# A change to a kernel

A Trainium2 kernel in raw Bass. Each change is traced through the code before it is run; then its result is given, and at the end why.

## The inputs

From the reference program:

~~~python
kernel_name = 'mk_gnn_resnorm_d1_gnn_r8_9b1783'
~~~

The reference program's inputs, by name, type and shape:

~~~text
x: float32 [6250, 256]
src: int32 [106250]
dst: int32 [106250]
edge_weight1: float32 [106250, 1]
L0_gnn_Wq: float32 [256, 256]
L0_gnn_Wk: float32 [256, 256]
L0_gnn_Wv: float32 [256, 256]
L0_gnn_Wp: float32 [256, 256]
L0_gnn_bp: float32 [256]
L0_gnn_ln1_g: float32 [256]
L0_gnn_ln1_b: float32 [256]
L0_gnn_ln2_g: float32 [256]
L0_gnn_ln2_b: float32 [256]
L0_gnn_W1: float32 [256, 1024]
L0_gnn_b1: float32 [1024]
L0_gnn_W2: float32 [1024, 256]
L0_gnn_b2: float32 [256]
~~~

## The kernel

This version passes the check below. Parts that the changes do not touch are left out, as marked.

~~~python
import numpy as np
import concourse.bass as bass
from concourse import mybir
from concourse.alu_op_type import AluOpType as ALU
from contextlib import ExitStack
f32, i32, bf16 = mybir.dt.float32, mybir.dt.int32, mybir.dt.bfloat16
ACT = mybir.ActivationFunctionType
AX = mybir.AxisListType
P = 128
N, DIM, H, HD = 6250, 256, 8, 32
E = 106250
FFN = 4 * DIM
EPS = 1e-5
NT = 125
T_TILES = N // NT
E_TILES = -(-E // P)
STEPS = E_TILES + T_TILES - 1
BLK = 8
BLOCKS = STEPS // BLK
RING = 3
CT = 7
TAB = CT * P
HC = HD + 1
XC = H * HC
KVC = DIM + XC
# ... lines 26 to 34 left out
def tables_and_projections(nc, dram, sbuf):
    q_parts, t_acc = sbuf["q_parts"], sbuf["t_acc"]
    with ExitStack() as ctx:
        def sb(name, shape, dt):
            return ctx.enter_context(nc.sbuf_tensor("a_" + name, shape, dt))
        def pb(name, shape, dt):
            return ctx.enter_context(nc.psum_tensor("a_" + name, shape, dt))
        def sem(name):
            return ctx.enter_context(nc.semaphore(name))
# ... lines 44 to 52 left out
        ident = sb("ident", [P, P], f32)
# ... lines 54 to 61 left out
        turn = sb("turn", [P, T_TILES - 1], f32)
# ... lines 63 to 67 left out
        dst_i = sb("dst_i", [P, CT, P], i32)
        src_i = sb("src_i", [P, CT, P], i32)
        bias_g = sb("bias_g", [P, CT, P], f32)
        loc = sb("loc", [P, CT, P], f32)
        src_f = sb("src_f", [P, CT, P], f32)
# ... lines 73 to 80 stand in the diff
        fl_t = sb("fl_t", [P, 2, CT], f32)
        guard = sb("guard", [1, P], f32)
        idx_t = sb("idx_t", [P, CT, P], i32)
# ... lines 84 to 87 left out
        sp_go = sem("sp_go")
# ... lines 89 to 94 left out
        consts = sem("consts")
# ... lines 96 to 108 left out
        tabs_stored = sem("tabs_stored")
        block = ctx.enter_context(nc.Block())
        @block.gpsimd
        def _(pool):
            nc.gpsimd.iota(steps_i[:], pattern=[[P, CT]], base=0, channel_multiplier=1).then_inc(consts, 1)
            nc.gpsimd.iota(tid_i[:], pattern=[[1, T_TILES - 1]], base=1, channel_multiplier=0).then_inc(consts, 1)
            nc.gpsimd.memset(ones[:], 1.0).then_inc(consts, 1)
            nc.gpsimd.memset(guard[:], -7.0 * SENT).then_inc(consts, 1)
            nc.gpsimd.memset(ident[:], 0.0).then_inc(consts, 1)
            pool.wait_ge(consts, 5)
            nc.gpsimd.affine_select(out=ident[:], in_=ident[:], compare_op=ALU.not_equal, fill=1.0, base=0,
                                    pattern=[[-1, P]], channel_multiplier=1).then_inc(consts, 1)
            nc.gpsimd.memset(kvst[:], 1.0).then_inc(consts, 1)
            pool.wait_ge(edge_ready, 1)
            for c in range(CT):
                for dst, table in ((dst_i, "dst"), (src_i, "src"), (bias_g, "bias")):
                    nc.gpsimd.indirect_dma_start(
                        out=dst[:, c, :], out_offset=None, in_=dram[table],
                        in_offset=bass.IndirectOffsetOnAxis(ap=edge_i[:, c:c + 1], axis=0)).then_inc(rows_in, 16)
            nc.gpsimd.memset(t_acc[:], 0.0).then_inc(consts, 1)
            pool.wait_ge(loc_ready, 1)
            pool.dma_start(dram["loc"][1:TAB + 1, :].rearrange("(c p) e -> p c e", p=P), loc[:]).then_inc(loc_out, 16)
            pool.dma_start(dram["loc"][0:1, :], guard[:]).then_inc(loc_out, 16)
            pool.dma_start(dram["loc"][TAB + 1:TAB + 2, :], guard[:]).then_inc(loc_out, 16)
            pool.wait_ge(loc_out, 48)
            pool.dma_start(before[:], dram["loc"][0:TAB, P - 1:P].rearrange("(c p) o -> p (c o)", p=P),
                           allow_slow_non_contiguous=True).then_inc(near_in, 16)
            pool.dma_start(after[:], dram["loc"][2:TAB + 2, 0:1].rearrange("(c p) o -> p (c o)", p=P),
# ... lines 137 to 150 stand in the diff
                         allow_slow_non_contiguous=True).then_inc(last_in, 16)
            for h, name in enumerate(("Wk", "Wv")):
                sp.dma_start(wkv[:, :, h * DIM:(h + 1) * DIM],
# ... lines 154 to 156 left out
            def load_chunk(n, chunk):
                sp.dma_start(xc[:, n], xt[:, :, bass.ds(chunk * (CH * NT), XW)]).then_inc(x_in[n], 16)
            load_chunk(0, 0)
            load_chunk(1, 1)
            def store(tile, r, n):
                sp.wait_ge(kv_out, 2 * tile + 6)
                sp.sem_inc(sp_go, 1)
                sp.dma_start(dram["kv"][bass.ds(tile * NT, NT), :], kvst[0:NT, r, :]).then_inc(kv_stored[r], 16)
            with sp.Fori(0, CHUNKS // 2) as k:
                for n in range(2):
# ... lines 167 to 169 left out
                    sp.sem_inc(sp_go, 1)
                    load_chunk(n, 2 * k + n + 2)
            with sp.Fori(0, CHUNKS // 2 - 1) as k:
                for n in range(2):
                    sp.wait_ge(x_used, 2 * k + n + 1 + CHUNKS)
                    sp.sem_inc(sp_go, 1)
# ... lines 176 to 179 left out
        def _(pe):
# ... lines 181 to 185 left out
            with pe.Fori(0, CHUNKS // 2) as k:
                for n in range(2):
                    pe.wait_ge(x_in[n], 16 * k + 16)
                    for i in range(CH):
                        m = 5 * n + i
                        pe.wait_ge(kv_out, 20 * k + 2 * m + 2)
                        for c in range(2):
                            last = nc.tensor.matmul(kv_ps[m % 2][0:NT, :], xc[:, n, c, NT * i:NT * i + NT],
                                                    wkv[:, c, :], start=(c == 0), stop=(c == 1))
                        last.then_inc(kv_made, 1)
                    pe.drain().then_inc(x_used, 1)
            with pe.Fori(0, CHUNKS // 2) as k:
                for n in range(2):
                    pe.wait_ge(x_in[n], 16 * k + 16 + 16 * (CHUNKS // 2))
                    for i in range(CH):
                        m = 5 * n + i
                        pe.wait_ge(q_dve, 30 * k + 3 * m + 1)
                        for c in range(2):
                            last = nc.tensor.matmul(q_ps[m % 2][:, 0:DIM], xc[:, n, c, NT * i:NT * i + P],
                                                    wq[:, c, :], start=(c == 0), stop=(c == 1))
                        last.then_inc(q_made, 1)
                    pe.drain().then_inc(x_used, 1)
            pe.wait_ge(tabs_ready, 1)
            for c in range(CT):
                for n, src in enumerate((src_f, bias_g)):
                    if c > 0:
                        pe.wait_ge(tab_copied, 2 * c - 1 + n)
                    nc.tensor.transpose(tab_ps[n][:, 0:P], src[:, c, :], ident[:]).then_inc(tab_turned, 1)
        @block.scalar
        def _(act):
            act.sem_inc(kv_out, 4)
            act.wait_ge(consts, 7)
            with act.Fori(0, CHUNKS // 2) as k:
                for m in range(10):
# ... lines 220 to 225 left out
                    nc.scalar.activation(kvst[0:NT, r, 0:DIM], kv_ps[m % 2][0:NT, 0:DIM], ACT.Copy).then_inc(kv_out, 1)
                    nc.scalar.activation(
                        kvst[0:NT, r, DIM:KVC].rearrange("p (h c) -> p h c", c=HC)[:, :, 0:HD],
                        kv_ps[m % 2][0:NT, DIM:2 * DIM].rearrange("p (h c) -> p h c", c=HD), ACT.Copy).then_inc(kv_out, 1)
            with act.Fori(0, CHUNKS // 2) as k:
                for m in range(10):
                    act.wait_ge(q_made, 10 * k + m + 1)
                    nc.scalar.activation(q_parts[:, bass.ds(10 * k + m, 1), 0:DIM],
                                         q_ps[m % 2][:, 0:DIM], ACT.Copy).then_inc(q_hi, 1)
            for c in range(CT):
                for n, dst in enumerate((idx_t, bias_t)):
                    act.wait_ge(tab_turned, 2 * c + n + 1)
                    nc.scalar.activation(dst[:, c, :], tab_ps[n][:, 0:P], ACT.Copy).then_inc(tab_copied, 1)
# ... lines 239 to 243 left out
        def _(dve):
            done = [0]
            def step(ins):
                done[0] += 1
# ... lines 248 to 253 stand in the diff
            step(V.tensor_scalar(bound[:], tid_f[:], float(NT), None, ALU.mult))
            dve.wait_ge(last_in, 16)
            step(V.tensor_copy(last_f[:], last_i[:]))
            grid = [P, CT, T_TILES - 1]
            V.tensor_tensor(cmp[:], last_f[:].unsqueeze(2).to_broadcast(grid), bound[:].unsqueeze(1).to_broadcast(grid),
# ... lines 259 to 275 left out
            step(V.tensor_tensor(loc[:], loc[:], first_node[:].unsqueeze(2).to_broadcast(cube), ALU.subtract))
            dve.sem_inc(loc_ready, 1)
            step(V.memset(nq_s[:], 0.0))
            step(V.tensor_tensor(nq_s[:, :, 1:P], loc[:, :, 1:P], loc[:, :, 0:P - 1], ALU.not_equal))
            step(V.tensor_scalar(nq_s[:, :, 1:P], nq_s[:, :, 1:P], -BIG, None, ALU.mult))
# ... lines 281 to 287 stand in the diff
                step(V.tensor_scalar(fl_t[:, 0], loc[:, :, at], 0.0, None, ALU.is_ge))
                step(V.tensor_scalar(fl_t[:, 1], loc[:, :, at], NT - 1.0, None, ALU.is_le))
                step(V.tensor_tensor(flag[:, n], flag[:, n], fl_t[:, 0], ALU.mult))
                step(V.tensor_tensor(flag[:, n], flag[:, n], fl_t[:, 1], ALU.mult))
            step(V.tensor_tensor(flag[:, 2], loc[:, :, 0], loc[:, :, P - 1], ALU.is_equal))
            step(V.tensor_tensor(flag[:, 3], loc[:, :, 0], first_node[:], ALU.add))
            for at, n, to in ((P - 1, 1, ROW_LAST), (0, 0, ROW_FIRST)):
                step(V.tensor_tensor(wrk[0][:], loc[:], loc[:, :, at:at + 1].to_broadcast(cube), ALU.is_equal))
                step(V.tensor_tensor(wrk[0][:], wrk[0][:], flag[:, n].unsqueeze(2).to_broadcast(cube), ALU.mult))
# ... lines 297 to 303 stand in the diff
                for m in range(10):
                    n = m % 2
                    part = [q_parts[:, bass.ds(10 * k + m, 1), g * DIM:(g + 1) * DIM] for g in range(3)]
                    dve.wait_ge(q_hi, 10 * k + m + 1)
                    V.tensor_tensor(q_rest[:, n:n + 1, :], q_ps[n][:, 0:DIM].unsqueeze(1), part[0], ALU.subtract).then_inc(q_dve, 1)
# ... lines 309 to 311 left out
                    V.tensor_tensor(part[2], q_rest[:, n:n + 1, :], part[1], ALU.subtract).then_inc(q_dve, 1)
def edge_loop(nc, dram, sbuf):
    q_parts, t_acc = sbuf["q_parts"], sbuf["t_acc"]
    with ExitStack() as ctx:
        def sb(name, shape, dt):
            return ctx.enter_context(nc.sbuf_tensor("b_" + name, shape, dt))
        def pb(name, shape, dt):
            return ctx.enter_context(nc.psum_tensor("b_" + name, shape, dt))
        def sem(name):
            return ctx.enter_context(nc.semaphore(name))
# ... lines 322 to 328 stand in the diff
        lanes = sb("lanes", [P, BLK, XC], f32)
        flat = lanes[:].rearrange("p s c -> p (s c)")
        L = BLK * H
# ... lines 332 to 355 stand in the diff
        tiles_in = [sem(f"tiles_in{n}") for n in range(RING)]
        nq_in = [sem(f"nq_in{n}") for n in range(RING)]
        mod_in = sem("mod_in")
        gathered = [sem(f"gathered{n}") for n in range(RING)]
        kv_free = sem("kv_free")
        pool_go = sem("pool_go")
# ... lines 362 to 368 stand in the diff
        score_ready = sem("score_ready")
        score_turned = sem("score_turned")
        fwd_done = sem("fwd_done")
        max_ready = sem("max_ready")
# ... lines 373 to 381 stand in the diff
        cut_copied = sem("cut_copied")
        cut_stored = [sem(f"cut_stored{n}") for n in range(2)]
        max_stored = sem("max_stored")
        block = ctx.enter_context(nc.Block())
# ... lines 386 to 398 stand in the diff
                pool.wait_ge(kv_free, b + 1)
                pool.sem_inc(pool_go, 1)
                for j in range(BLK):
                    nc.gpsimd.indirect_dma_start(
                        out=kv[:, q * BLK + j, :], out_offset=None, in_=dram["kv"],
                        in_offset=bass.IndirectOffsetOnAxis(ap=idx[:, q, j:j + 1], axis=0)).then_inc(gathered[q], 16)
# ... lines 405 to 410 left out
        def _(sp):
            def load_idx(b, turn, q):
                sp.wait_ge(gathered[q], BLK * 16 * turn)
# ... lines 414 to 423 stand in the diff
                sp.wait_ge(score_ready, free)
                sp.sem_inc(sp_go, 1)
                sp.dma_start(bias[:, q, :], dram["bias_t"][:, bass.ds(b * BLK, BLK)]).then_inc(bias_in[q], 16)
                sp.wait_ge(max_ready, free)
# ... lines 428 to 441 stand in the diff
                sp.sem_inc(sp_go, 1)
# ... lines 443 to 457 stand in the diff
            with sp.Fori(0, TURNS) as k:
                for q in range(RING):
                    slot(RING * k + q, k, q)
# ... lines 461 to 472 stand in the diff
                return nc.values_load_multi_w_load_instructions(
                    tiles[0:1, q, :], engines=[PE], min_val=0, max_val=T_TILES - 1,
# ... lines 475 to 481 stand in the diff
                        last = nc.tensor.matmul(
                            q_ps[pair % 2][:, j % 2, :], pick_t[:, q, j * P:(j + 1) * P],
                            q_parts[:, bass.ds(tile[j], 1), part * DIM:(part + 1) * DIM],
                            start=(part == 0), stop=(part == 2))
                last.then_inc(q_ready, 1)
            def turn_score(b, q):
# ... lines 488 to 518 stand in the diff
                pick_q(0, 0, pair, tile)
# ... lines 520 to 535 stand in the diff
                    act.wait_ge(acc_done, BLK * b + j + 1)
# ... lines 537 to 559 stand in the diff
                V.tensor_tensor(prod[:, pair % 2], kv[:, q * BLK + 2 * pair:q * BLK + 2 * pair + 2, 0:DIM],
                                q_ps[pair % 2][:], ALU.mult).then_inc(prod_done, 1)
            def reduce(b, q, pair):
                dve.wait_ge(prod_done, 4 * b + pair + 1 + 2)
# ... lines 564 to 566 left out
            def finish_score(b, turn, q):
                dve.wait_ge(bias_in[q], 16 * turn + 16)
                dve.wait_ge(reduced, 4 * b + 4 + 2)
                s = score[:, q, :].rearrange("p (s h) -> p s h", h=H)
# ... lines 571 to 584 stand in the diff
                V.tensor_tensor_scan(seg_max[:, ::-1], nq[q][:, 1:NQ][:, ::-1], fwd[:, ::-1], -BIG,
                                     ALU.add, ALU.max).then_inc(max_ready, 1)
                if more:
                    dve.wait_ge(gathered[q1], BLK * 16 * t1 + BLK * 16)
# ... lines 589 to 592 left out
                V.tensor_tensor(diff[:], score[:, q, :], max_e, ALU.subtract).then_inc(diff_ready, 1)
                if more:
                    multiply(b + 1, q1, 2)
                    reduce(b + 1, q1, 1)
# ... lines 597 to 604 stand in the diff
                tile = nc.values_load_multi_w_load_instructions(
# ... lines 606 to 616 stand in the diff
                    dve.wait_ge(acc_done, BLK * b + j)
# ... lines 618 to 633 stand in the diff
                reduce(0, 0, pair)
# ... lines 635 to 643 stand in the diff
        def sb(name, shape, dt):
            return ctx.enter_context(nc.sbuf_tensor("m_" + name, shape, dt))
        def pb(name, shape, dt):
            return ctx.enter_context(nc.psum_tensor("m_" + name, shape, dt))
        def sem(name):
            return ctx.enter_context(nc.semaphore("m_" + name))
        rows = [P] * (CT - 1) + [STEPS - P * (CT - 1)]
        first = sb("first", [P, CT, XC], f32)
        last = sb("last", [P, CT, XC], f32)
# ... lines 653 to 670 left out
        ends = sb("ends", [P, CT], f32)
        at_i = sb("at_i", [P, CT], i32)
        sel = sb("sel", [H, XC], f32)
        ident = sb("ident", [P, P], f32)
# ... lines 675 to 677 left out
        consts = sem("consts")
# ... lines 679 to 700 left out
        def _(pool):
# ... lines 702 to 705 left out
            nc.gpsimd.memset(ident[:], 0.0).then_inc(consts, 1)
            nc.gpsimd.memset(sel[:], 1.0).then_inc(consts, 1)
            nc.gpsimd.iota(spare_i[:], pattern=[[P, CT]], base=N, channel_multiplier=1).then_inc(consts, 1)
            pool.wait_ge(consts, 10)
            nc.gpsimd.affine_select(out=ident[:], in_=ident[:], compare_op=ALU.not_equal, fill=1.0, base=0,
                                    pattern=[[-1, P]], channel_multiplier=1).then_inc(consts, 1)
            nc.gpsimd.affine_select(out=sel[:], in_=sel[:], compare_op=ALU.is_ge, fill=0.0, base=0,
                                    pattern=[[1, XC]], channel_multiplier=-HC).then_inc(consts, 1)
            pool.wait_ge(consts, 12)
            nc.gpsimd.affine_select(out=sel[:], in_=sel[:], compare_op=ALU.is_ge, fill=0.0, base=HC - 1,
                                    pattern=[[-1, XC]], channel_multiplier=HC).then_inc(consts, 1)
# ... lines 717 to 724 left out
        def _(sp):
            sp.wait_ge(consts, 5)
            full = P * (CT - 1)
            for n in range(2):
                sp.dma_start(maxes[:, n, 0:CT - 1, :], dram["cut_max"][n, 0:full * H]
                             .rearrange("(c p h) -> p c h", p=P, h=H)).then_inc(loaded, 16)
                sp.dma_start(maxes[0:rows[-1], n, CT - 1, :], dram["cut_max"][n, full * H:]
                             .rearrange("(p h) -> p h", h=H)).then_inc(loaded, 16)
            for n, f in enumerate((0, 2)):
                sp.dma_start(flag_row[:, n], dram["flag"][f:f + 1, :].to_broadcast([H, TAB])).then_inc(loaded, 16)
# ... lines 735 to 797 left out
        def _(dve):
            V = nc.vector
            done = [0]
            def step(ins):
                done[0] += 1
                ins.then_inc(made, 1)
                dve.wait_ge(made, done[0])
# ... lines 805 to 834 left out
            def scale(buf, n):
# ... lines 836 to 854 left out
def node_loop(nc, dram, out):
    with ExitStack() as ctx:
        def sb(name, shape, dt):
            return ctx.enter_context(nc.sbuf_tensor("n_" + name, shape, dt))
        def pb(name, shape, dt):
            return ctx.enter_context(nc.psum_tensor("n_" + name, shape, dt))
        def sem(name):
            return ctx.enter_context(nc.semaphore("n_" + name))
        R = 4
# ... lines 864 to 869 left out
        ident = sb("ident", [P, P], f32)
# ... lines 871 to 894 left out
        consts = sem("consts")
# ... lines 896 to 900 left out
        sp_go = sem("sp_go")
# ... lines 902 to 920 left out
        TURNS = (T_TILES - 3) // R
# ... lines 922 to 928 left out
        def _(sp):
# ... lines 930 to 941 left out
            def slot(t, r):
                if not isinstance(t, int) or t + 5 < T_TILES:
                    load(t + 5, (r + 1) % R)
                sp.wait_ge(res_ready, t + 1 + 2)
                sp.sem_inc(sp_go, 1)
                sp.dma_start(out[bass.ds(t * NT, NT), :], res[:, r % 2]).then_inc(res_stored[r % 2], 16)
# ... lines 948 to 959 left out
        def _(pool):
# ... lines 961 to 963 left out
            nc.gpsimd.affine_select(out=ident[:], in_=ident[:], compare_op=ALU.not_equal, fill=1.0, base=0,
                                    pattern=[[-1, P]], channel_multiplier=1).then_inc(consts, 1)
# ... lines 966 to 985 left out
            def slot(t, r, k, ahead):
                if ahead >= 2:
                    root(0, 3 * t + 3)
                    add_h1(t + 2, (r + 2) % R)
                root(1, 3 * t + 2 + min(ahead, 2))
                if ahead >= 3:
                    add_x(t + 3, (r + 3) % R, k + 1 if r >= 1 else k)
                root(2, 3 * t + 3 + min(ahead, 2))
            turns(pool, slot)
        @block.tensor
        def _(pe):
# ... lines 997 to 1036 left out
            def slot(t, r, k, ahead):
                n = r % 2
                turn_h1(t, n)
                if ahead >= 1:
                    project(t + 1, 1 - n)
                up(t, n)
                if ahead >= 2:
                    turn_attn(t + 2, n)
                down(t, n)
            turns(pe, slot)
        @block.scalar
        def _(act):
            act.wait_ge(w_in, 16 * 10)
            def copy_attn(t, n):
                act.wait_ge(attn_turned, t + 1)
                nc.scalar.activation(attn_t[:, n], at_ps, ACT.Copy).then_inc(attn_copied, 1)
            def copy_h1(t, n):
                act.wait_ge(h1_turned, t + 1)
                nc.scalar.activation(h1_t[:, n], ht_ps, ACT.Copy).then_inc(h1_copied, 1)
            def gelu(t, n):
                for half in range(2):
                    act.wait_ge(up_done, 2 * t + half + 1)
# ... lines 1059 to 1065 left out
            act.sem_inc(act_done, 2)
            copy_attn(0, 0)
            copy_attn(1, 1)
            def slot(t, r, k, ahead):
                n = r % 2
                copy_h1(t, n)
                gelu(t, n)
                if ahead >= 2:
                    copy_attn(t + 2, n)
            turns(act, slot)
        @block.vector
        def _(dve):
# ... lines 1078 to 1080 left out
            def divide(t, r, turn):
                n = r % 2
                dve.wait_ge(t_loaded[r], 16 * turn + 16)
# ... lines 1084 to 1091 left out
                V.tensor_tensor(attn[:, n].rearrange("p (h d) -> p h d", d=HD), v[:, :, 0:HD],
                                rden[:].unsqueeze(2).to_broadcast([NT, H, HD]), ALU.mult).then_inc(attn_ready, 1)
            def moments(buf, n, made_, base):
                dve.wait_ge(made_, base)
                V.bn_stats(stat[:, n], buf).then_inc(made_, 1)
                dve.wait_ge(made_, base + 1)
                dve.sem_inc(dve_go, 1)
                V.bn_aggr(mv[:, n], stat[:, n]).then_inc(made_, 1)
                dve.wait_ge(made_, base + 2)
# ... lines 1101 to 1103 left out
            def first_norm(t, r):
# ... lines 1105 to 1112 left out
                dve.wait_ge(rstd_ready, t + 1 if isinstance(t, int) and t < 2 else 3 * t - 3)
                V.scalar_tensor_tensor(h1[:, n], y[:], rstd[:, 0], vec["ln1_b"][0:NT], ALU.mult, ALU.add).then_inc(h1_ready, 1)
            def finish(t, r, count):
# ... lines 1116 to 1126 left out
                V.scalar_tensor_tensor(z[:], z[:], rstd[:, 1], x_b[:, r], ALU.mult, ALU.add).then_inc(made3, 1)
                moments(z[:], 2, made3, b + 5)
                dve.wait_ge(rstd_ready, count + 1)
                V.tensor_scalar(res[:, n], z[:], mv[:, 2, 0:1], rstd[:, 2], ALU.subtract, ALU.mult).then_inc(res_ready, 1)
            dve.sem_inc(res_ready, 2)
# ... lines 1132 to 1136 left out
            def slot(t, r, k, ahead):
                if ahead >= 2:
                    first_norm(t + 2, (r + 2) % R)
                if ahead >= 3:
                    divide(t + 3, (r + 3) % R, k + 1 if r >= 1 else k)
                dve.wait_ge(res_stored[r % 2], 16 * (2 * k + r // 2))
                finish(t, r, 3 * t + 2 + min(ahead, 2))
            turns(dve, slot)
def build(nc, dram, out):
    def scratch(name, shape, dt):
        dram[name] = nc.dram_tensor("d_" + name, shape, dt, kind="Internal").ap()
# ... lines 1148 to 1155 stand in the diff
    scratch("bias_t", [P, TAB], f32)
    scratch("cut", [2, STEPS, XC], f32)
    scratch("cut_max", [2, STEPS * H], f32)
    scratch("t", [N + TAB, XC], f32)
# ... lines 1160 to 1167 left out
def kernel(**inputs):
# ... lines 1169 to 1172 left out
    def rows(v, fill):
        v = v.reshape(-1)
        return np.concatenate([v, np.full(TAB * P - E, fill, v.dtype)]).reshape(TAB, P)
    x_t = a["x"].T
    arrays = {
# ... lines 1178 to 1183 stand in the diff
    dram = {n: nc.dram_tensor("in_" + n, v.shape, mybir.dt.from_np(v.dtype), kind="ExternalInput").ap()
            for n, v in arrays.items()}
    out = nc.dram_tensor("out", (N, DIM), f32, kind="ExternalOutput").ap()
# ... lines 1187 to 1189 left out
~~~

## The check

Each version is built for the chip and then run in the instruction-level simulator with its race detector on. The run must end, and the outputs must be finite and agree with the reference within bounds. A version can fail by a data race, a semaphore race, a deadlock, NaN or inf, wrong values, a read of memory that it has not written, or a refusal by the build. The simulator fills memory that was never written with NaN and refuses most reads of bytes that still belong to an earlier tile.

## Change 1, to the kernel above

~~~diff
--- before.py
+++ after.py
@@ -73,8 +73,7 @@
         wrk = [sb(f"wrk{n}", [P, CT, P], f32) for n in range(2)]
         row = sb("row", [P, CT, P], f32)
         nq_s = sb("nq_s", [P, CT, NQ], f32)
-        row_b = sb("row_b", [P, CT, P], bf16)
-        mod_b = sb("mod_b", [P, CT, P], bf16)
+        hot = sb("hot", [P, 2, 3, CT, P], bf16)
         before = sb("before", [P, CT], f32)
         after = sb("after", [P, CT], f32)
         flag = sb("flag", [P, 4, CT], f32)
@@ -137,14 +136,15 @@
                            allow_slow_non_contiguous=True).then_inc(near_in, 16)
             pool.wait_ge(tabs_ready, 1)
             pool.dma_start(dram["nq"].rearrange("(c p) e -> p c e", p=P), nq_s[:]).then_inc(tabs_stored, 16)
-            pool.dma_start(dram["row"].rearrange("(c p) e -> p c e", p=P), row_b[:]).then_inc(tabs_stored, 16)
-            pool.dma_start(dram["mod"].rearrange("(c p) e -> p c e", p=P), mod_b[:]).then_inc(tabs_stored, 16)
+            for n in range(2):
+                for g in range(3):
+                    pool.dma_start(dram["hot"][n, g].rearrange("(c p) e -> p c e", p=P), hot[:, n, g]).then_inc(tabs_stored, 16)
             pool.dma_start(dram["tile"].rearrange("o (c p) -> p (o c)", p=P), tile_i[:],
                            allow_slow_non_contiguous=True).then_inc(tabs_stored, 16)
             for n in range(4):
                 pool.dma_start(dram["flag"][n:n + 1, :].rearrange("o (c p) -> p (o c)", p=P), flag[:, n],
                                allow_slow_non_contiguous=True).then_inc(tabs_stored, 16)
-            pool.wait_ge(tabs_stored, 16 * 8)
+            pool.wait_ge(tabs_stored, 16 * 12)
         @block.sync
         def _(sp):
             sp.dma_start(last_i[:], dram["dst"][:, P - 1:P].rearrange("(c p) o -> p (c o)", p=P),
@@ -248,6 +248,11 @@
                 ins.then_inc(made, 1)
                 dve.wait_ge(made, done[0])
             V = nc.vector
+            def split(n):
+                step(V.tensor_tensor(wrk[0][:], row[:], row[:], ALU.mult))
+                step(V.tensor_copy(hot[:, n, 0], wrk[0][:]))
+                step(V.tensor_tensor(hot[:, n, 1], wrk[0][:], hot[:, n, 0], ALU.subtract))
+                step(V.tensor_copy(hot[:, n, 2], row[:]))
             dve.wait_ge(consts, 2)
             step(V.tensor_copy(steps_f[:], steps_i[:]))
             step(V.tensor_copy(tid_f[:], tid_i[:]))
@@ -281,7 +286,7 @@
             step(V.tensor_scalar(wrk[0][:], loc[:], NT - 1.0, 200.0, ALU.is_gt, ALU.mult))
             step(V.scalar_tensor_tensor(row[:], loc[:], -1.0, wrk[0][:], ALU.max, ALU.add))
             step(V.tensor_scalar(row[:], row[:], float(NO_ROW), None, ALU.min))
-            step(V.tensor_copy(row_b[:], row[:]))
+            split(0)
             dve.wait_ge(near_in, 32)
             for n, (at, near) in enumerate(((0, before), (P - 1, after))):
                 step(V.tensor_tensor(flag[:, n], loc[:, :, at], near[:], ALU.is_equal))
@@ -297,7 +302,7 @@
                 step(V.tensor_scalar(wrk[1][:], row[:], -1.0, float(to), ALU.mult, ALU.add))
                 step(V.tensor_tensor(wrk[1][:], wrk[1][:], wrk[0][:], ALU.mult))
                 step(V.tensor_tensor(row[:], row[:], wrk[1][:], ALU.add))
-            step(V.tensor_copy(mod_b[:], row[:]))
+            split(1)
             dve.sem_inc(tabs_ready, 1)
             dve.sem_inc(q_dve, 6)
             with dve.Fori(0, CHUNKS // 2) as k:
@@ -322,7 +327,6 @@
         PE, DVE = mybir.EngineType.PE, mybir.EngineType.DVE
         kv = sb("kv", [P, RING * BLK, KVC], f32)
         pick_t = sb("pick_t", [P, RING, BLK * P], bf16)
-        sum_t = sb("sum_t", [P, BLK * P], bf16)
         sum_w = sb("sum_w", [P, BLK * P], f32)
         xw = sb("xw", [P, 4, XC], f32)
         prod = sb("prod", [P, 2, 2, DIM], f32)
@@ -332,24 +336,29 @@
         nq = [flat[0:L, n * 132:n * 132 + NQ] for n in range(RING)]
         fwd = flat[0:L, 400:400 + P]
         seg_max = flat[0:L, 528:528 + P]
+        K0, KN = 64, 5
+        factors = flat.bitcast(bf16)
+        rowf = [factors[K0:K0 + KN, n * BLK * P:(n + 1) * BLK * P] for n in range(RING)]
+        modf = factors[K0:K0 + KN, RING * BLK * P:(RING + 1) * BLK * P]
+        grid_f = sb("grid_f", [P, P], f32)
+        grid = sb("grid", [P, P], bf16)
         idx = sb("idx", [P, RING, BLK], i32)
         bias = sb("bias", [P, RING, BLK], f32)
         tiles = sb("tiles", [1, RING, BLK], i32)
         score = sb("score", [P, RING, L], f32)
         diff = sb("diff", [P, L], f32)
         prob = sb("prob", [P, L], f32)
-        iota_p_i = sb("iota_p_i", [P, 1], i32)
-        iota_p = sb("iota_p", [P, 1], f32)
+        one = sb("one", [P, 1], f32)
         ident = sb("ident", [P, P], f32)
-        ident_b = sb("ident_b", [P, P], bf16)
         q_ps = [pb(f"q_ps{n}", [P, 2, DIM], f32) for n in range(2)]
         o_ps = [pb(f"o_ps{n}", [P, 512], f32) for n in range(4)]
-        sum_ps = pb("sum_ps", [P, BLK * P], bf16)
+        hot_ps = pb("hot_ps", [P, 512], f32)
         turn_ps = pb("turn_ps", [P, 512], f32)
         score_t = turn_ps[0:L, 0:P]
         max_e = turn_ps[:, P:P + L]
         consts = sem("consts2")
-        iota_ready = sem("iota_ready")
+        grid_in = sem("grid_in")
+        grid_ready = sem("grid_ready")
         idx_in = [sem(f"idx_in{n}") for n in range(RING)]
         row_in = [sem(f"row_in{n}") for n in range(RING)]
         bias_in = [sem(f"bias_in{n}") for n in range(RING)]
@@ -362,7 +371,8 @@
         pe_go = sem("pe_go")
         dve_go = sem("dve_go")
         sp_go = sem("sp_go")
-        pick_ready = sem("pick_ready")
+        hot_made = sem("hot_made")
+        hot_used = sem("hot_used")
         q_ready = sem("q_ready")
         prod_done = sem("prod_done")
         reduced = sem("reduced")
@@ -373,9 +383,6 @@
         max_turned = sem("max_turned")
         diff_ready = sem("diff_ready")
         prob_ready = sem("prob_ready")
-        sumt_ready = sem("sumt_ready")
-        sum_turned = sem("sum_turned")
-        sum_ready = sem("sum_ready")
         x_ready = sem("x_ready")
         summed = sem("summed")
         acc_done = sem("acc_done")
@@ -386,13 +393,13 @@
         TURNS = BLOCKS // RING
         @block.gpsimd
         def _(pool):
-            nc.gpsimd.iota(iota_p_i[:], pattern=[[0, 1]], base=0, channel_multiplier=1).then_inc(consts, 1)
+            nc.gpsimd.memset(factors[K0:K0 + KN, :], 1.0).then_inc(consts, 1)
+            pool.wait_ge(consts, 1)
+            nc.gpsimd.memset(one[:], 1.0).then_inc(consts, 1)
             nc.gpsimd.memset(ident[:], 0.0).then_inc(consts, 1)
-            nc.gpsimd.memset(ident_b[:], 0.0).then_inc(consts, 1)
             pool.wait_ge(consts, 3)
-            for m in (ident, ident_b):
-                nc.gpsimd.affine_select(out=m[:], in_=m[:], compare_op=ALU.not_equal, fill=1.0, base=0,
-                                        pattern=[[-1, P]], channel_multiplier=1).then_inc(consts, 1)
+            nc.gpsimd.affine_select(out=ident[:], in_=ident[:], compare_op=ALU.not_equal, fill=1.0, base=0,
+                                    pattern=[[-1, P]], channel_multiplier=1).then_inc(consts, 1)
             def gather(b, turn, q):
                 pool.wait_ge(idx_in[q], 16 * turn + 16)
                 pool.sem_inc(pool_go, 1)
@@ -414,10 +421,6 @@
                 sp.sem_inc(sp_go, 1)
                 sp.dma_start(idx[:, q, :], dram["idx"][:, bass.ds(b * BLK, BLK)]).then_inc(idx_in[q], 16)
             def load(b, q, free):
-                sp.wait_ge(q_ready, 4 * free)
-                sp.sem_inc(sp_go, 1)
-                sp.dma_start(pick_t[:, q, :], dram["row"][bass.ds(b * BLK, BLK), :].rearrange("s e -> (s e)")
-                             .unsqueeze(0).to_broadcast([P, BLK * P])).then_inc(row_in[q], 16)
                 sp.wait_ge(acc_done, BLK * free)
                 sp.sem_inc(sp_go, 1)
                 sp.dma_start(tiles[:, q, :], dram["tile"][:, bass.ds(b * BLK, BLK)]).then_inc(tiles_in[q], 16)
@@ -428,14 +431,23 @@
                 sp.sem_inc(sp_go, 1)
                 sp.dma_start(nq[q], dram["nq"][bass.ds(b * BLK, BLK), :].unsqueeze(1)
                              .to_broadcast([BLK, H, NQ])).then_inc(nq_in[q], 16)
+            def load_rows(b, q):
+                sp.dma_start(rowf[q][0:3, :].rearrange("g (s e) -> g s e", e=P),
+                             dram["hot"][0, :, bass.ds(b * BLK, BLK), :]).then_inc(row_in[q], 16)
             def load_mod(b):
-                sp.wait_ge(sum_turned, b)
-                sp.sem_inc(sp_go, 1)
-                sp.dma_start(sum_t[:], dram["mod"][bass.ds(b * BLK, BLK), :].rearrange("s e -> (s e)")
-                             .unsqueeze(0).to_broadcast([P, BLK * P])).then_inc(mod_in, 16)
+                sp.dma_start(modf[0:3, :].rearrange("g (s e) -> g s e", e=P),
+                             dram["hot"][1, :, bass.ds(b * BLK, BLK), :]).then_inc(mod_in, 16)
             def slot(b, turn, q):
                 if not isinstance(b, int) or b + 3 < BLOCKS:
                     load_idx(b + 3, turn + 1, q)
+                if not isinstance(b, int) or b + 3 < BLOCKS:
+                    sp.wait_ge(hot_made, 4 * b + 2)
+                    sp.sem_inc(sp_go, 1)
+                    load_rows(b + 3, q)
+                if not isinstance(b, int) or b + 1 < BLOCKS:
+                    sp.wait_ge(hot_made, 4 * b + 6)
+                    sp.sem_inc(sp_go, 1)
+                    load_mod(b + 1)
                 if not isinstance(b, int) or b + 2 < BLOCKS:
                     load(b + 2, (q + 2) % RING, b)
                 sp.wait_ge(max_ready, b + 1)
@@ -443,15 +455,16 @@
                 for n, at in enumerate((0, P - 1)):
                     sp.dma_start(dram["cut_max"][n:n + 1, bass.ds(b * L, L)].rearrange("o l -> l o"),
                                  seg_max[:, at:at + 1], allow_slow_non_contiguous=True).then_inc(max_stored, 16)
-                if not isinstance(b, int) or b + 1 < BLOCKS:
-                    load_mod(b + 1)
                 for half in range(2):
                     sp.wait_ge(cut_copied, BLK * b + 4 * half + 4 + 4)
                     sp.sem_inc(sp_go, 1)
                     sp.dma_start(dram["cut"][:, bass.ds(b * BLK + 4 * half, 4), :],
                                  lanes[ROW_FIRST:ROW_LAST + 1, 4 * half:4 * half + 4, :]).then_inc(cut_stored[half], 16)
+            sp.dma_start(grid_f[K0:K0 + KN, :], dram["grid"]).then_inc(grid_in, 16)
+            sp.wait_ge(consts, 4)
             for b in range(3):
                 load_idx(b, 0, b)
+                load_rows(b, b)
             load(0, 0, 0)
             load(1, 1, 0)
             load_mod(0)
@@ -461,12 +474,13 @@
             for b in range(RING * TURNS, BLOCKS):
                 slot(b, TURNS, b % RING)
             sp.wait_ge(idx_in[RING - 1], 16 * (TURNS + 1))
+            sp.wait_ge(row_in[RING - 1], 16 * (TURNS + 1))
             sp.wait_ge(max_stored, 32 * BLOCKS)
             for half in range(2):
                 sp.wait_ge(cut_stored[half], 16 * BLOCKS)
         @block.tensor
         def _(pe):
-            pe.wait_ge(consts, 5)
+            pe.wait_ge(consts, 4)
             def load_tiles(turn, q):
                 pe.wait_ge(tiles_in[q], 16 * turn + 16)
                 pe.sem_inc(pe_go, 1)
@@ -475,7 +489,7 @@
                     skip_runtime_bounds_check_because="a count of at most T_TILES - 1 comparisons")[1]
             def pick_q(b, q, pair, tile):
                 if pair == 0:
-                    pe.wait_ge(pick_ready, b + 1)
+                    pe.wait_ge(hot_used, 3 if isinstance(b, int) and b == 0 else 4 * b + 1)
                 pe.wait_ge(prod_done, 4 * b + pair + 1)
                 for j in (2 * pair, 2 * pair + 1):
                     for part in range(3):
@@ -488,31 +502,57 @@
                 pe.wait_ge(score_ready, b + 1)
                 pe.sem_inc(pe_go, 1)
                 nc.tensor.transpose(score_t, score[:, q, :], ident[:]).then_inc(score_turned, 1)
-            def slot(b, turn, q, more):
-                q1 = (q + 1) % RING
+            def hot_rows(b, turn, q, half, n):
+                if half == 0:
+                    pe.wait_ge(row_in[q], 16 * turn + 16)
+                pe.wait_ge(hot_used, n + 1)
+                nc.tensor.matmul(hot_ps[:], grid[K0:K0 + KN, :], rowf[q][:, half * 512:(half + 1) * 512],
+                                 start=True, stop=True).then_inc(hot_made, 1)
+            def hot_mod(b, half, n):
+                if half == 0:
+                    pe.wait_ge(mod_in, 16 * b + 16)
+                pe.wait_ge(hot_used, n + 1)
+                for j in range(4):
+                    at = (4 * half + j) * P
+                    last = nc.tensor.matmul(hot_ps[:, j * P:(j + 1) * P], modf[:, at:at + P], grid[K0:K0 + KN, :],
+                                            start=True, stop=True)
+                last.then_inc(hot_made, 1)
+            def slot(b, turn, q, more, more2):
+                q1, q2 = (q + 1) % RING, (q + 2) % RING
+                t2 = turn + 1 if q >= 1 else turn
+                n = 4 * b + 6
                 if more:
                     tile = load_tiles(turn + 1 if q == 2 else turn, q1)
-                    for pair in range(2):
-                        pick_q(b + 1, q1, pair, tile)
+                    pick_q(b + 1, q1, 0, tile)
+                    if more2:
+                        hot_rows(b + 2, t2, q2, 0, n)
+                    pick_q(b + 1, q1, 1, tile)
                 pe.wait_ge(max_ready, b + 1)
                 pe.sem_inc(pe_go, 1)
                 nc.tensor.transpose(max_e, seg_max, ident[0:L, 0:L]).then_inc(max_turned, 1)
-                pe.wait_ge(sumt_ready, b + 1)
-                pe.wait_ge(sum_ready, b)
-                for j in range(BLK):
-                    last = nc.tensor.transpose(sum_ps[:, j * P:(j + 1) * P], sum_t[:, j * P:(j + 1) * P], ident_b[:])
-                last.then_inc(sum_turned, 1)
                 if more:
+                    if more2:
+                        hot_rows(b + 2, t2, q2, 1, n + 1)
                     for pair in range(2, 4):
                         pick_q(b + 1, q1, pair, tile)
-                pe.wait_ge(sum_ready, b + 1)
                 for j in range(BLK):
-                    pe.wait_ge(x_ready, BLK * b + j + 1)
+                    if j % 4 == 0:
+                        pe.wait_ge(hot_used, 4 * b + (6 if more else 4) + j // 4)
+                    if j % 2 == 0:
+                        pe.wait_ge(x_ready, BLK // 2 * b + j // 2 + 1)
                     pe.wait_ge(cut_copied, BLK * b + j + 1)
                     nc.tensor.matmul(o_ps[j % 4][:, 0:XC], sum_w[:, j * P:(j + 1) * P], xw[:, j % 4, :],
                                      start=True, stop=True).then_inc(summed, 1)
                     if j == 3 and more:
                         turn_score(b + 1, q1)
+                    if j % 4 == 3 and more:
+                        hot_mod(b + 1, j // 4, n + (2 if more2 else 0) + j // 4)
+            pe.wait_ge(grid_ready, 1)
+            for b in range(2):
+                for half in range(2):
+                    hot_rows(b, 0, b, half, 2 * b + half)
+            for half in range(2):
+                hot_mod(0, half, 4 + half)
             pe.sem_inc(summed, 4)
             tile = load_tiles(0, 0)
             for pair in range(4):
@@ -520,16 +560,28 @@
             turn_score(0, 0)
             with pe.Fori(0, TURNS) as k:
                 for q in range(RING):
-                    slot(RING * k + q, k, q, True)
+                    slot(RING * k + q, k, q, True, True)
             for b in range(RING * TURNS, BLOCKS):
-                slot(b, TURNS, b % RING, b + 1 < BLOCKS)
+                slot(b, TURNS, b % RING, b + 1 < BLOCKS, b + 2 < BLOCKS)
         @block.scalar
         def _(act):
             act.sem_inc(cut_copied, 4)
-            def slot(b):
-                act.wait_ge(sum_turned, b + 1)
-                act.wait_ge(summed, BLK * b + 4)
-                nc.scalar.activation(sum_w[:], sum_ps[:], ACT.Copy).then_inc(sum_ready, 1)
+            act.sem_inc(hot_used, 1)
+            act.wait_ge(consts, 4)
+            act.wait_ge(grid_in, 16)
+            nc.scalar.activation(grid[K0:K0 + KN, :], grid_f[K0:K0 + KN, :], ACT.Copy).then_inc(grid_ready, 1)
+            def hot(dst, n):
+                act.wait_ge(hot_made, n + 1)
+                nc.scalar.activation(dst, hot_ps[:], ACT.Relu, scale=-1.0, bias=one[:]).then_inc(hot_used, 1)
+            def hot_rows(q, half, n):
+                hot(pick_t[:, q, half * 512:(half + 1) * 512], n)
+            def hot_mod(half, n):
+                hot(sum_w[:, half * 512:(half + 1) * 512], n)
+            def slot(b, q, more, more2):
+                n = 4 * b + 6
+                if more2:
+                    for half in range(2):
+                        hot_rows((q + 2) % RING, half, n + half)
                 act.wait_ge(diff_ready, b + 1)
                 nc.scalar.activation(prob[:], diff[:], ACT.Exp).then_inc(prob_ready, 1)
                 for j in range(BLK):
@@ -537,23 +589,26 @@
                     if j % 4 == 0:
                         act.wait_ge(cut_stored[j // 4], 16 * b)
                     nc.scalar.activation(lanes[96:P, j, :], o_ps[j % 4][96:P, 0:XC], ACT.Copy).then_inc(cut_copied, 1)
+                    if j == 1 and more:
+                        hot_mod(0, n + (2 if more2 else 0))
+                if more:
+                    hot_mod(1, n + (3 if more2 else 1))
+            for b in range(2):
+                for half in range(2):
+                    hot_rows(b, half, 2 * b + half)
+            for half in range(2):
+                hot_mod(half, 4 + half)
             with act.Fori(0, TURNS) as k:
                 for q in range(RING):
-                    slot(RING * k + q)
+                    slot(RING * k + q, q, True, True)
             for b in range(RING * TURNS, BLOCKS):
-                slot(b)
+                slot(b, b % RING, b + 1 < BLOCKS, b + 2 < BLOCKS)
         @block.vector
         def _(dve):
             V = nc.vector
-            dve.wait_ge(consts, 5)
-            V.tensor_copy(iota_p[:], iota_p_i[:]).then_inc(iota_ready, 1)
-            dve.wait_ge(iota_ready, 1)
             dve.sem_inc(prod_done, 2)
             dve.sem_inc(reduced, 2)
             dve.sem_inc(kv_free, RING)
-            def pick(b, turn, q):
-                dve.wait_ge(row_in[q], 16 * turn + 16)
-                V.tensor_scalar(pick_t[:, q, :], pick_t[:, q, :], iota_p[:], None, ALU.is_equal).then_inc(pick_ready, 1)
             def multiply(b, q, pair):
                 dve.wait_ge(reduced, 4 * b + pair + 1)
                 dve.wait_ge(q_ready, 4 * b + pair + 1)
@@ -571,14 +626,11 @@
                 V.scalar_tensor_tensor(s, s, float(1.0 / np.sqrt(HD)),
                                        bias[:, q, :].unsqueeze(2).to_broadcast([P, BLK, H]),
                                        ALU.mult, ALU.add).then_inc(score_ready, 1)
-            def slot(b, turn, q, more, more2):
+            def slot(b, turn, q, more):
                 q1, t1 = (q + 1) % RING, (turn + 1 if q == 2 else turn)
-                q2, t2 = (q + 2) % RING, (turn + 1 if q >= 1 else turn)
                 dve.wait_ge(nq_in[q], 16 * turn + 16)
                 dve.wait_ge(score_turned, b + 1)
                 V.tensor_tensor_scan(fwd, nq[q][:, 0:P], score_t, -BIG, ALU.add, ALU.max).then_inc(fwd_done, 1)
-                dve.wait_ge(mod_in, 16 * b + 16)
-                V.tensor_scalar(sum_t[:], sum_t[:], iota_p[:], None, ALU.is_equal).then_inc(sumt_ready, 1)
                 dve.wait_ge(fwd_done, b + 1)
                 dve.wait_ge(max_stored, 32 * b)
                 dve.wait_ge(max_turned, b)
@@ -597,8 +649,6 @@
                     multiply(b + 1, q1, 3)
                     reduce(b + 1, q1, 2)
                     reduce(b + 1, q1, 3)
-                    if more2:
-                        pick(b + 2, t2, q2)
                     finish_score(b + 1, t1, q1)
                 dve.wait_ge(tiles_in[q], 16 * turn + 16)
                 dve.sem_inc(dve_go, 1)
@@ -606,11 +656,12 @@
                     tiles[0:1, q, :], engines=[DVE], min_val=0, max_val=T_TILES - 1,
                     skip_runtime_bounds_check_because="a count of at most T_TILES - 1 comparisons")[1]
                 def weigh(j):
-                    dve.wait_ge(summed, BLK * b + j + 1)
+                    dve.wait_ge(summed, BLK * b + j + 2)
                     ins = V.tensor_tensor(
-                        xw[:, j % 4, :].rearrange("p (h c) -> p h c", c=HC),
-                        kv[:, q * BLK + j, DIM:KVC].rearrange("p (h c) -> p h c", c=HC),
-                        prob[:, j * H:(j + 1) * H].unsqueeze(2).to_broadcast([P, H, HC]), ALU.mult)
+                        xw[:, j % 4:j % 4 + 2, :].rearrange("p s (h c) -> p s h c", c=HC),
+                        kv[:, q * BLK + j:q * BLK + j + 2, DIM:KVC].rearrange("p s (h c) -> p s h c", c=HC),
+                        prob[:, j * H:(j + 2) * H].rearrange("p (s h) -> p s h", h=H).unsqueeze(3)
+                        .to_broadcast([P, 2, H, HC]), ALU.mult)
                     ins.then_inc(x_ready, 1)
                 def accumulate(j):
                     dve.wait_ge(summed, BLK * b + j + 1 + 4)
@@ -618,16 +669,15 @@
                     at = t_acc[:, bass.ds(tile[j], 1), :]
                     V.tensor_tensor(at, at, o_ps[j % 4][:, 0:XC].unsqueeze(1), ALU.add).then_inc(acc_done, 1)
                 dve.wait_ge(prob_ready, b + 1)
-                for j in range(BLK):
+                weigh(0)
+                for j in range(2, BLK, 2):
                     weigh(j)
-                    if j >= 2:
-                        accumulate(j - 2)
-                dve.wait_ge(x_ready, BLK * b + BLK)
+                    accumulate(j - 2)
+                    accumulate(j - 1)
+                dve.wait_ge(x_ready, BLK // 2 * b + BLK // 2)
                 dve.sem_inc(kv_free, 1)
                 accumulate(BLK - 2)
                 accumulate(BLK - 1)
-            pick(0, 0, 0)
-            pick(1, 0, 1)
             dve.wait_ge(gathered[0], BLK * 16)
             for pair in range(4):
                 multiply(0, 0, pair)
@@ -635,9 +685,9 @@
             finish_score(0, 0, 0)
             with dve.Fori(0, TURNS) as k:
                 for q in range(RING):
-                    slot(RING * k + q, k, q, True, True)
+                    slot(RING * k + q, k, q, True)
             for b in range(RING * TURNS, BLOCKS):
-                slot(b, TURNS, b % RING, b + 1 < BLOCKS, b + 2 < BLOCKS)
+                slot(b, TURNS, b % RING, b + 1 < BLOCKS)
 def merge_cuts(nc, dram, sbuf):
     t_acc = sbuf["t_acc"]
     with ExitStack() as ctx:
@@ -1148,8 +1198,7 @@
     scratch("kv", [N, KVC], f32)
     scratch("loc", [TAB + 2, P], f32)
     scratch("nq", [TAB, NQ], f32)
-    scratch("row", [TAB, P], bf16)
-    scratch("mod", [TAB, P], bf16)
+    scratch("hot", [2, 3, TAB, P], bf16)
     scratch("tile", [1, TAB], i32)
     scratch("flag", [4, TAB], f32)
     scratch("idx", [P, TAB], i32)
@@ -1178,6 +1227,8 @@
         "dst": rows(a["dst"], SENT), "src": rows(a["src"], 0), "bias": rows(a["edge_weight1"], 0), "x": a["x"],
         "xT": np.concatenate([x_t, x_t, np.zeros((DIM, XT_COLS - 2 * N), x_t.dtype)], axis=1),
     }
+    at = np.arange(P, dtype=np.float32)
+    arrays["grid"] = np.stack([at * 0 + 1, at * 0 + 1, -2 * at, at * at // P * P, at * at % P])
     for n in ("Wq", "Wk", "Wv", "Wp", "W1", "W2", "b1", "bp", "ln1_g", "ln1_b", "b2", "ln2_g", "ln2_b"):
         arrays[n] = a["L0_gnn_" + n]
     arrays = {n: np.ascontiguousarray(v) for n, v in arrays.items()}
~~~

### Trace

1. The diff in order.
- Phase A SBUF: `row_b`, `mod_b` become `hot` `[P,2,3,CT,P]` bf16.
- Phase A stores: six `hot` DMAs replace two; `tabs_stored` goes from 16·8 to 16·12.
- Phase A vector: `split(0)`, `split(1)` write r² high, r² low and r.
- Edge loop memory: `sum_t`, `iota_p`, `ident_b` go. `factors`, a bf16 view of `lanes` at partitions 64 to 68, `grid_f`, `grid`, `one` and PSUM `hot_ps` come.
- Semaphores: five go; `grid_in`, `grid_ready`, `hot_made`, `hot_used` come.
- Pool: constants now total 4. SP: `load_rows`, `load_mod`, a new slot order and a final `row_in` wait.
- PE: `hot_rows`, `hot_mod`, new waits. ACT: Relu evacuations. DVE: `pick` removed, `weigh` takes two steps at a time.
- DRAM: `hot` scratch and `grid` input.

2. Sizes. E_TILES = 831, T_TILES = 50, STEPS = 880, BLOCKS = 110, TURNS = 36, TAB = 896. Blocks 108 and 109 are the tail.

3. Is the one-hot arithmetic exact? `grid` holds 1, 1, -2p, 128·floor(p²/128), p² mod 128. Largest entries are 254 and 126·128, each within bf16's 8 significant bits. The factor rows are high(r²), low(r²), r, 1, 1, so the product is (r-p)². For |r| up to 255 the low part fits 8 bits, and fp32 sums are exact. `ACT.Relu, scale=-1.0, bias=one[:]` gives 1 at r = p, otherwise 0; r = -1 at p = 0 gives 0. NO_ROW's definition is left out; the range used with 128 rows makes a value above 255 unlikely.

4. Is the orientation right? `hot_rows` has lhsT `grid` [5,128] and rhs [5,512], so the result is [p,e], as `pick_t` held. `hot_mod` swaps them and yields [e,p], what the old transpose put in `sum_w`. Both operands are bf16 and start at partition 64, a legal row tile.

5. Does `factors` collide with something in `lanes`? The width is 8·264 = 2112 fp32 = 4224 bf16; `modf` ends at 4096. `nq`, `fwd`, `seg_max` use partitions 0 to 63, and ACT writes `lanes[96:P]`. Partitions 64 to 68 are separate. The cut store reads ROW_FIRST to ROW_LAST, whose values are left out; ACT's 96:P copy is its visible producer.

6. Who fills the five rows? Pool's memset writes 1.0 to all five; DMAs then overwrite three. `sp.wait_ge(consts, 4)` precedes the first `load_rows`, and the pool increments are 1+1+1+1 = 4. Rows 67 and 68 stay 1.0. PE and ACT wait for 4 too, which covers `one`. DVE drops its `consts` wait, and its printed code no longer reads any pool constant.

7. PSUM: `q_ps` 2, `o_ps` 4, `hot_ps` 1, `turn_ps` 1, eight banks. `hot_mod` uses four `start=True` writes in one bank. The Trainium skill's page on PSUM says this clears written-bits, not data; nothing accumulates afterwards, so this is harmless. All writers of `hot_ps` use the same row tile, so the row-tile collision does not arise.

8. Is `hot_ps` guarded? ACT starts `hot_used` at 1. Matmul group n waits `n + 1`, meaning n evacuations done; evacuation n waits `hot_made` n+1. Prologue on both: rows 0 use n = 0,1; rows 1 use 2,3; mod 0 uses 4,5. Slot 0 has n = 6: rows 2 at 6,7, mod 1 at 8,9. Slot 107 uses 434 to 437. Slot 108 has no rows: mod 109 is 438,439 on both engines. Slot 109 has none. The sequences agree.

9. Do readers wait enough? Rows b (b≥2) are groups 4b-2, 4b-1, so `hot_used` 4b+1 is right; block 1 needs 5, block 0 needs 3, both given. Mod b is groups 4b+4, 4b+5: halves need 4b+6 and 4b+7. For b = 108, that is 438, 439, right. For 109, groups 438, 439 need 440, 441, and 4·109+4 = 440. Right.

10. Can ACT overwrite an operand in use? `sum_w` half 0 for b+1 follows `hot_mod`, which PE issues after j = 3; half 1 after j = 7. The Trainium skill's page on TensorE says matmuls complete in program order, so `hot_made` implies the reads are over. `pick_t` slot (b+2)%3 was last read for b-1, whose products fed `diff_ready` b, already awaited by ACT in slot b-1.

11. DMA reuse. `load_rows(b+3)` waits `hot_made` 4b+2: block 0 needs 2, block 1 needs 4, later blocks 4b. `load_mod(b+1)` waits 4b+6, exactly mod b's last group. Each wait also shows that PE passed the earlier `row_in` or `mod_in` wait, so no two loads share an open count. The last loop trip loads block 110, table rows 880 to 887, inside 896; `row_in[2]` ends at 37·16, which the final wait names.

12. Deadlock, middle slot b. PE's `hot_rows(b+2)` needs a load from SP slot b-1 and ACT's mod b half 1, at the end of ACT slot b-1, after all its copies. Those need only DVE's accumulations of b-1 and PE's j = 7, all earlier. ACT then evacuates both row halves before `diff_ready`, which lets PE issue pairs 2 and 3, DVE finish score b+1, and `turn_score` run. At j = 3 PE needs `cut_copied` 8b+4, met before slot b. `hot_mod` half 0 needs `load_mod(b+1)`: SP slot b follows copies of b-1 and `hot_made` 4b+6, both past. ACT waits for it after copy 1, while PE's j = 4, 5 need copies 0 and 1 only; j = 6 needs copy 2, after that evacuation. No cycle. Half 1 follows PE's j = 7 and ACT's copy 7.

13. Pair `weigh`. weigh(j) overwrites the buffers of matmuls j-4 and j-3. With the initial 4, `summed` must be 8b+j-2+4 = 8b+j+2, the wait given. It increments four times per block; PE waits 4b+j//2+1, DVE 4b+4. weigh(2) needs 8b+4, met at entry; weigh(4) needs matmuls 0 and 1, which weigh(0) supplied. `prob` as [P,2,8,33] with stride 0 has three free dims, and its first two merge; the skill's vector page gives three 3-D patterns for this layout, so it fits.

14. Phase A values and stores. `split` runs serially through `step`; `wrk[0]` is rewritten before its next use in the flag loop, and is free in `split(1)`. DMA count is 1+6+1+4 = 12. Destination views are [P,7,128] on both sides. Every row of `hot` in DRAM is written before the edge loop.

15. Space. The edge loop shrinks. Phase A gains 10752 - 3584 = 7168 bytes per partition. `q_parts` and `t_acc` alone are about 129600 bytes if bf16 and fp32, and the printed tables add roughly 50000. Shapes of `kvst`, `xc`, `wkv` and others are left out, so the total cannot be formed. This stays the main open risk.

16. Weighing. No printed line shows a fault: counts, tail cases and ring reuse all close. The riskiest new access is ACT's early overwrite of `sum_w` at j = 1; it closes with `hot_mod` issued after PE's j = 3 and ACT's `hot_made` wait. Residual risks are phase A space and builder acceptance of the bitcast view. The forecast is a pass.

Verdict before the run: it passes the check (chance of passing: 80 in 100).

### Result

The version passed the check.

## Why change 1 passed

A near version failed with a semaphore race:

~~~text
SemaphoreRace: The program ends on core 0 but no engine of the core is ordered after these semaphore increments. Wait for each on core 0 before the program ends (a plain Pool drain also waits for Pool's own DMAs):
  semaphore $138 row_in2: SP (I-1593) (incremented it to 592)
~~~

From that version to this one:

~~~diff
--- before.py
+++ after.py
@@ -475,4 +475,5 @@
                 slot(b, TURNS, b % RING)
             sp.wait_ge(idx_in[RING - 1], 16 * (TURNS + 1))
+            sp.wait_ge(row_in[RING - 1], 16 * (TURNS + 1))
             sp.wait_ge(max_stored, 32 * BLOCKS)
             for half in range(2):
~~~

The change adds `load_rows(b + 3, q)` to the SP slot. In the loop the guard's first term is true, because `b` is not an int, so the load always issues. The last trip (k = 35, q = 2, b = 107) therefore loads block 110, which does not exist in the computation. The access is in bounds: rows 880 to 887 of 896.

`row_in[2]` gets one increment of 16 from the prologue and 36 from the loop, so it ends at 37·16 = 592. The last PE wait on it is for block 107, `16 * turn + 16` with turn 35, or 576. Slot 108 has `more2` false and waits for no rows. Only `sp.wait_ge(row_in[RING - 1], 16 * (TURNS + 1))`, also 592, orders an engine after that load.

The near version differs by exactly this line. Its message names `row_in2`, an SP instruction and 592. The deciding rule comes from the message: some engine must be ordered after every DMA's semaphore increment before the program ends. `idx_in[RING - 1]` has the same kind of final wait one line above. The other new risk, early reuse of `sum_w` and `hot_ps`, is held by `hot_made` and `hot_used`.

The trace in hindsight. The forecast was right. Step 11 decided it: block 110, 37·16 and the final wait.

Step 12 is false where it says the copies "need only DVE's accumulations of b-1 and PE's j = 7". In slot b-1 they also need `diff_ready` at b, through the activation before them, and `act.wait_ge(cut_stored[j // 4], 16 * b)`, there 16·(b-1), from SP's stores in slot b-2. Those are earlier, so no cycle follows.

Steps 3 (`NO_ROW`), 5 (`ROW_FIRST`, `ROW_LAST`) and 15 (phase A shapes) rested on left-out lines. The pass settles for the check the build, space and values. It does not settle chip behaviour.

To carry over. When a change adds a prefetch inside a loop whose last trip loads a block that no engine consumes, compare the semaphore's final count with the largest wait on it, and look for a closing wait that reaches that count.
